# A change to a kernel

A Trainium2 kernel in Tile for eight cores. Each change is traced through the code before it is run; then its result is given, and at the end why.

## The inputs

From the reference program:

~~~python
kernel_name = 'mk_conv_preact_d1_conv_nchw768_a461b6'
_drawn_inputs = setup_float32
def setup_float32(seed: int = 0):
    np.random.seed(seed)
    _w = jnp.asarray
    def _rec_inputs():
        import jax
        import jax.numpy as jnp
        _gk = jax.random.key(0)
        x = -0.0001538 + 1 * jax.random.normal(jax.random.fold_in(_gk, 1), (8, 768, 32, 32), jnp.float32)
        return x
    x = _rec_inputs()
    def _L0_conv_setup():
        import jax, jax.numpy as jnp
        import numpy as np
        HEADS = 12
        key = jax.random.key(0)
        ks = jax.random.split(key, 5)
        B, C, H, W = (8, 768, 32, 32)
        s = 1.0 / np.sqrt(C)
        x = jax.random.normal(ks[0], (B, C, H, W), dtype=jnp.float32)
        Wq = jax.random.normal(ks[1], (C, C), dtype=jnp.float32) * s
        Wk = jax.random.normal(ks[2], (C, C), dtype=jnp.float32) * s
        Wv = jax.random.normal(ks[3], (C, C), dtype=jnp.float32) * s
        Wp = jax.random.normal(ks[4], (C, C), dtype=jnp.float32) * s
        return {'x': x, 'Wq': Wq, 'Wk': Wk, 'Wv': Wv, 'Wp': Wp}
    _L0_conv_all = _L0_conv_setup()
    _L0_conv_in = {k: v for k, v in _L0_conv_all.items() if k in ('Wq', 'Wk', 'Wv', 'Wp', )}
    del _L0_conv_all
    return {
        "x": x,
        "L0_conv_Wq": _L0_conv_in["Wq"],
        "L0_conv_Wk": _L0_conv_in["Wk"],
        "L0_conv_Wv": _L0_conv_in["Wv"],
        "L0_conv_Wp": _L0_conv_in["Wp"],
    }
def setup_float32(seed=0):
    import zlib
    import numpy as np
    out = dict(_drawn_inputs(seed))
    spreads = {}
    factors = {}
    for name, (base, spread) in spreads.items():
        noise = np.random.default_rng([zlib.crc32(name.encode()), seed]).standard_normal(out[name].shape)
        drawn = base * np.exp(spread * noise) if base else spread * noise
        out[name] = jnp.asarray(drawn.astype(out[name].dtype))
    for name, factor in factors.items():
        out[name] = (out[name] * factor).astype(out[name].dtype)
    return out
def setup_inputs():
    return {k: jnp.asarray(v).astype(jnp.bfloat16) for k, v in setup_float32(0).items()}
~~~

## The kernel

This version passes the check below.

~~~python
import ml_dtypes
import numpy as np
import concourse.bass as bass
import concourse.tile as tile
from concourse import mybir
from concourse.kernels.custom_comms.operand import get_peer_info
from concourse.libnrt import PhysicalAddress
from concourse.replica_groups import logical_to_physical_core_id
BF = mybir.dt.bfloat16
F32 = mybir.dt.float32
AF = mybir.ActivationFunctionType
ALU = mybir.AluOpType
ENG = mybir.EngineType
CHUNKS = [(0, 768), (768, 256)]
JP = 2
def input_shard_spec():
    return {"x": (("core_a", "core_b", "hbm"), None, None, None)}
def kernel(tc, ins, outs):
    nc = tc.nc
    xd = ins["x"].rearrange("o (p j) h w -> p (o j) (h w)", j=6)
    outd = outs[0].rearrange("b (p j) h w -> p b j (h w)", j=6)
    wd = {k: ins["L0_conv_W" + k] for k in "qkvp"}
    ident_d = nc.inline_tensor(np.eye(128).astype(ml_dtypes.bfloat16), name="ident_c")
    grp = np.kron(np.eye(32), np.full((4, 4), 1.0 / 24)).astype(np.float32)
    grp_d = nc.inline_tensor(grp, name="grp_c")
    from contextlib import ExitStack
    es = ExitStack()
    pers = es.enter_context(tc.sbuf_pool(name="pers", bufs=1))
    psS = es.enter_context(tc.psum_pool(name="psS", bufs=2))
    psV = es.enter_context(tc.psum_pool(name="psV", bufs=1))
    psM = es.enter_context(tc.psum_pool(name="psM", bufs=2))
    ptp = es.enter_context(tc.sbuf_pool(name="ptp", bufs=6))
    atp = es.enter_context(tc.sbuf_pool(name="atp", bufs=3))
    early = ExitStack()
    ep = early.enter_context(tc.sbuf_pool(name="early", bufs=1))
    x = pers.tile([128, 6, 1024], BF, name="x")
    ident = pers.tile([128, 128], BF, name="ident")
    G = pers.tile([128, 128], F32, name="G")
    kT = pers.tile([128, 6, 1024], BF, name="kT")
    qT = pers.tile([128, 6, 1024], BF, name="qT")
    V = pers.tile([128, 8, 12, 65], BF, name="V")
    aT = pers.tile([128, 6, 1024], BF, name="aT")
    WpT = pers.tile([128, 6, 768], BF, name="WpT")
    xn = ep.tile([128, 6, 1024], BF, name="xn")
    WT = {k: ep.tile([128, 6, 768], BF, name="WT" + k) for k in "qkv"}
    Wn = {k: ep.tile([128, 24, 192], BF, name="Wn" + k) for k in "kqvp"}
    def load_w(k, c0, c1, eng):
        for P in range(4):
            if k == "p":
                src = wd[k].rearrange("(C k) (ci P i) -> P k C ci i", k=32, P=4, i=32)[P]
                for ci in range(6):
                    eng.dma_start(out=Wn[k][32 * P : 32 * P + 32, c0:c1, 32 * ci : 32 * ci + 32], in_=src[:, c0:c1, ci, :])
            else:
                src = wd[k].rearrange("(C k) (P e) -> P k C e", k=32, P=4)[P]
                eng.dma_start(out=Wn[k][32 * P : 32 * P + 32, c0:c1, :], in_=src[:, c0:c1, :])
    load_w("k", 0, 4, nc.scalar)
    for j in range(6):
        nc.sync.dma_start(out=x[:, j, :], in_=xd[:, j, :])
    load_w("q", 0, 4, nc.scalar)
    nc.sync.dma_start(out=G[:], in_=grp_d[:, :])
    nc.sync.dma_start(out=ident[:], in_=ident_d[:, :])
    load_w("v", 0, 12, nc.sync)
    load_w("k", 4, 24, nc.sync)
    load_w("q", 4, 24, nc.sync)
    load_w("v", 12, 24, nc.sync)
    load_w("p", 0, 24, nc.sync)
    nc.gpsimd.memset(V[:, :, :, 64:65], 1.0)
    epst = pers.tile([128, 1], F32, name="epst")
    nc.gpsimd.memset(epst[:], 1e-5)
    warm = pers.tile([128, 1], F32, name="warm")
    nc.scalar.activation(warm[:], epst[:], AF.Sqrt)
    def wt_unit(k, t):
        def go():
            if k == "p":
                src = Wn[k][:, 4 * t : 4 * t + 4, :].rearrange("p C (j i) -> p j C i", j=6)
                dst = WpT
            else:
                src = Wn[k][:, 4 * t : 4 * t + 4, :].rearrange("p C (i j) -> p j C i", j=6)
                dst = WT[k]
            for j in range(6):
                nc.vector.transpose(dst[:, j, 128 * t : 128 * t + 128], src[:, j])
        return go
    DT, AT = (0, 1, 3, 4), (2, 5)
    st = pers.tile([128, 8, 6], F32, name="st")
    sa = pers.tile([128, 4], F32, name="sa")
    junk = ep.tile([128, 1024], BF, name="junk")
    for i, j in enumerate(DT):
        for h in range(2):
            nc.vector.bn_stats(st[:, 2 * i + h, :], x[:, j, 512 * h : 512 * h + 512])
    for i, j in enumerate(AT):
        nc.scalar.activation(junk[:], x[:, j, :], AF.Copy, accum_out=sa[:, i : i + 1])
        nc.scalar.activation(junk[:], x[:, j, :], AF.Square, accum_out=sa[:, 2 + i : 3 + i])
    mv = pers.tile([128, 2], F32, name="mv")
    nc.vector.bn_aggr(mv[:], st[:])
    m2 = pers.tile([128, 2], F32, name="m2")
    sb = pers.tile([128, 2], F32, name="sb")
    nc.vector.tensor_reduce(sb[:], sa[:].rearrange("p (s i) -> p s i", i=2), axis=mybir.AxisListType.X, op=ALU.add)
    nc.vector.tensor_scalar(sb[:], sb[:], 1.0 / 1024, None, op0=ALU.mult)
    nc.vector.scalar_tensor_tensor(mv[:, 1:2], mv[:, 0:1], mv[:, 0:1], mv[:, 1:2], op0=ALU.mult, op1=ALU.add)
    nc.vector.scalar_tensor_tensor(m2[:], mv[:], 4.0, sb[:], op0=ALU.mult, op1=ALU.add)
    gps = psV.tile([128, 2], F32, name="pv0")
    nc.tensor.matmul(gps[:], G[:], m2[:], start=True, stop=True)
    gs = pers.tile([128, 2], F32, name="gs")
    nc.vector.tensor_copy(gs[:], gps[:])
    nvar = pers.tile([128, 1], F32, name="nvar")
    nc.vector.scalar_tensor_tensor(nvar[:], gs[:, 0:1], gs[:, 0:1], gs[:, 1:2], op0=ALU.mult, op1=ALU.subtract)
    sd = pers.tile([128, 1], F32, name="sd")
    nc.scalar.activation(sd[:], nvar[:], AF.Sqrt, bias=epst[:], scale=-1.0)
    rstd = pers.tile([128, 1], F32, name="rstd")
    nc.vector.reciprocal(rstd[:], sd[:])
    nmr = pers.tile([128, 1], F32, name="nmr")
    nc.vector.scalar_tensor_tensor(nmr[:], gs[:, 0:1], -1.0, rstd[:], op0=ALU.mult, op1=ALU.mult)
    for j in range(6):
        if j in (2, 5):
            nc.scalar.activation(xn[:, j, :], x[:, j, :], AF.Identity, bias=nmr[:], scale=rstd[:])
        else:
            nc.vector.tensor_scalar(xn[:, j, :], x[:, j, :], gs[:, 0:1], rstd[:], op0=ALU.subtract, op1=ALU.mult)
    wt_unit("k", 0)()
    wt_unit("q", 0)()
    def qk_unit(k, dst, pair, n0, w):
        def go():
            pm = psM.tile([128, w], F32, name="mt")
            for j in range(6):
                nc.tensor.matmul(pm[:], WT[k][:, j, pair * 128 : pair * 128 + 128], xn[:, j, n0 : n0 + w], start=j == 0, stop=j == 5)
            nc.vector.tensor_copy(dst[:, pair, n0 : n0 + w], pm[:])
        return go
    def v_unit(half, mt):
        def go():
            pm = psM.tile([128, 6, 64], F32, name="mt")
            for j in range(6):
                nc.tensor.matmul(pm[:], xn[:, j, mt * 128 : mt * 128 + 128], WT["v"][:, j, half * 384 : half * 384 + 384], start=j == 0, stop=j == 5)
            nc.vector.tensor_copy(V[:, mt, half * 6 : half * 6 + 6, 0:64], pm[:])
        return go
    macros = []
    for c, (n0, w) in enumerate(CHUNKS):
        nbs = w // 128
        for pair in range(6):
            blocks = [(mt, nb) for mt in range(8) for nb in range(nbs)]
            slots = [blocks[i : i + 4] for i in range(0, len(blocks), 4)]
            for i in range(0, len(slots), 2):
                macros.append((c, pair, slots[i : i + 2], i == 0, i + 2 >= len(slots)))
    first = {}
    last = {}
    fmt = {}
    for i, (c, pair, sl, _, _) in enumerate(macros):
        for q in sl:
            for mt, nb in q:
                fmt.setdefault((c, pair, mt), i)
    for i, (c, pair, _, _, _) in enumerate(macros):
        first.setdefault((c, pair), i)
        last[(c, pair)] = i
    fillers = []
    def add(dl, ea, cost, fn):
        fillers.append((dl, len(fillers), ea, cost, fn))
    for t in range(3):
        add(0.05, 0, 0, wt_unit("v", t))
    for t in range(3, 6):
        add(first[(0, 3)] - 3, 0, 0, wt_unit("v", t))
    for t in range(1, 6):
        add(first[(0, t)] - 2, 0, 0, wt_unit("k", t))
        add(first[(0, t)] - 2, 0, 0, wt_unit("q", t))
    for mt in range(8):
        add(fmt[(0, 0, mt)] + 1, 0, 1180, v_unit(0, mt))
    for mt in range(8):
        add(fmt[(0, 3, mt)] + 1, 0, 1180, v_unit(1, mt))
    for pair in range(6):
        f = first[(0, pair)]
        if pair:
            add(f, 0, 1580, qk_unit("k", kT, pair, 0, 512))
            add(f, 0, 1580, qk_unit("q", qT, pair, 0, 512))
            add(f, 0, 1580, qk_unit("q", qT, pair, 512, 512))
        add(fmt[(0, pair, 4)], 0, 1580, qk_unit("k", kT, pair, 512, 512))
    fillers = fillers
    late = []
    attn = {}
    def tr_unit(c, pair):
        n0, w = CHUNKS[c]
        nbs = w // 128
        def go():
            pm = psM.tile([128, w], BF, name="mt")
            for nb in range(nbs):
                nc.tensor.transpose(pm[:, nb * 128 : nb * 128 + 128], attn[(c, pair)][:, nb, :], ident[:])
            nc.vector.tensor_copy(aT[:, pair, n0 : n0 + w], pm[:])
        return go
    for c, (n0, w) in enumerate(CHUNKS):
        for pair in range(6):
            e = last[(c, pair)] + 2.5
            add(e + 1, e, 66 * w / 128, tr_unit(c, pair))
    for t in range(6):
        add(first[(1, 0)] - 4 + 0.2 * t, 12, 0, wt_unit("p", t))
    state = {}
    def S_mms(k):
        c, pair, slots, _, _ = macros[k]
        n0, w = CHUNKS[c]
        for si, sl in enumerate(slots):
            sp = psS.tile([128, 2, 512], F32, name="S")
            runs = []
            for i, (mt, nb) in enumerate(sl):
                if runs and runs[-1][0] == mt:
                    runs[-1][3] += 1
                else:
                    runs.append([mt, nb, i, 1])
            for mt, nb, i, cnt in runs:
                for h in range(2):
                    r = slice(64 * h, 64 * h + 64)
                    nc.tensor.matmul(
                        sp[:, h, i * 128 : (i + cnt) * 128],
                        kT[r, pair, mt * 128 : mt * 128 + 128],
                        qT[r, pair, n0 + nb * 128 : n0 + (nb + cnt) * 128],
                        start=True, stop=True,
                    )
            pt = ptp.tile([128, 2, 512], BF, name="PT")
            nc.scalar.activation(pt[:], sp[:], AF.Exp, scale=0.125)
            state[(k, si)] = pt
    pvt = {}
    def PV_mms(k):
        c, pair, slots, isf, isl = macros[k]
        n0, w = CHUNKS[c]
        nbs = w // 128
        if isf:
            pvt[0] = psV.tile([128, nbs, 65], F32, name="pv0")
            pvt[1] = psV.tile([128, nbs, 65], F32, name="pv1")
        for si, sl in enumerate(slots):
            pt = state.pop((k, si))
            for i, (mt, nb) in enumerate(sl):
                for h in range(2):
                    nc.tensor.matmul(
                        pvt[h][:, nb, :],
                        pt[:, h, i * 128 : i * 128 + 128],
                        V[:, mt, 2 * pair + h, :],
                        start=(mt == 0 and nb == 0), stop=(mt == 7 and nb == nbs - 1),
                        skip_group_check=True,
                    )
        if isl:
            at = atp.tile([128, nbs, 128], BF, name="attn")
            for h in range(2):
                rc = atp.tile([128, nbs, 1], F32, name="rc%d" % h)
                nc.vector.reciprocal(rc[:], pvt[h][:, :, 64:65])
                nc.vector.tensor_tensor(at[:, :, 64 * h : 64 * h + 64], pvt[h][:, :, 0:64], rc[:].to_broadcast([128, nbs, 64]), op=ALU.mult)
            attn[(c, pair)] = at
    def run_fillers(k, force=False):
        pass
    opened = {}
    def proj_unit(c, j, n0, w, ot, jj, off):
        def go():
            pm = psM.tile([128, w], F32, name="mt")
            for ci in range(6):
                nc.tensor.matmul(pm[:], WpT[:, ci, j : 768 : 6], aT[:, ci, n0 : n0 + w], start=ci == 0, stop=ci == 5)
            nc.vector.tensor_tensor(ot[:, jj, off : off + w], pm[:], x[:, j, n0 : n0 + w], op=ALU.add)
        return go
    ms = tc.manual_schedule(engines={ENG.PE, ENG.Activation})
    ms.__enter__()
    qk_unit("k", kT, 0, 0, 512)()
    qk_unit("q", qT, 0, 0, 512)()
    qk_unit("q", qT, 0, 512, 512)()
    NM = len(macros)
    order = sorted(fillers)
    total = sum(f[3] for f in order)
    nph1 = first[(1, 0)]
    done_cost = 0.0
    def pump(k, lim, budget):
        used = 0.0
        while order:
            f = None
            for g in order:
                if g[2] <= k:
                    f = g
                    break
            if f is None:
                break
            if f[0] > lim and used >= budget:
                break
            order.remove(f)
            f[4]()
            used += f[3]
        return used
    ph1_cost = sum(f[3] for f in order if f[0] < nph1 + 1)
    for k in range(nph1):
        if k > 0:
            pass
        S_mms(k)
        if k > 0:
            PV_mms(k - 1)
        rem = sum(f[3] for f in order if f[0] < nph1)
        pump(k, k + 1, rem / (nph1 - k))
    pump(nph1, nph1, 0)
    early.close()
    lp = es.enter_context(tc.sbuf_pool(name="late", bufs=1))
    otp = es.enter_context(tc.sbuf_pool(name="otp", bufs=1))
    pieces = []
    for c, (n0, w) in enumerate(CHUNKS):
        for j0 in range(0, 6, JP):
            rv = lp.tile([128, 7, JP * w], BF, name="rv_%d_%d" % (c, j0))
            ot = otp.tile([128, JP, w], BF, name="ot_%d_%d" % (c, j0))
            pieces.append((c, j0, rv, ot))
    def add_proj(c):
        n0, w = CHUNKS[c]
        e = last[(c, 5)] + 3.5
        for c2, j0, rv, ot in pieces:
            if c2 != c:
                continue
            for jj in range(JP):
                for o in range(0, w, 512):
                    ww = min(512, w - o)
                    order.append((NM + 1, 10000 + len(order), e, 6 * ww * 0.513, proj_unit(c, j0 + jj, n0 + o, ww, ot, jj, o)))
    add_proj(0)
    order.sort()
    for k in range(nph1, NM):
        S_mms(k)
        PV_mms(k - 1)
        rem = sum(f[3] for f in order if f[2] < NM)
        pump(k, k + 1, rem / (NM - k))
    PV_mms(NM - 1)
    pump(NM + 10, NM + 10, 0)
    add_proj(1)
    pump(NM + 10, NM + 10, 0)
    ms.__exit__(None, None, None)
    with tc.collective(replica_groups=[list(range(8))], shared_outs=[p[2][:] for p in pieces], sems=len(pieces)) as cc:
        for arm in tc.SwitchCoreId([ENG.Pool, ENG.SP], n=128):
            r = arm.logical % 8
            base = arm.logical - r
            pas = [PhysicalAddress.from_phys(logical_to_physical_core_id(base + i, arm.node_id_4), node_id=arm.node_id_4) for i in range(8)]
            if r == 0:
                cc.wait_entry_barrier(synchronizes=[p[2][:] for p in pieces])
                infos = [get_peer_info(pas[i], pas[0]) for i in range(1, 8)]
                tot = sum(bin(i.peer_dma_mask).count("1") for i in infos)
                for i, (c, j0, rv, ot) in enumerate(pieces):
                    n0, w = CHUNKS[c]
                    for jj in range(JP):
                        nc.sync.dma_start(out=outd[:, 0, j0 + jj, n0 : n0 + w], in_=ot[:, jj, :])
                    cc.wait_inc(cc.sems[i], tot, acquire=[rv[:]])
                    for jj in range(JP):
                        nc.sync.dma_start(out=outd[:, 1:8, j0 + jj, n0 : n0 + w], in_=rv[:, :, jj * w : (jj + 1) * w])
            else:
                pi = get_peer_info(pas[r], pas[0])
                for i, (c, j0, rv, ot) in enumerate(pieces):
                    cc.remote_dma(rv[:, r - 1, :], ot[:].rearrange("p j n -> p (j n)"), remote_sem=cc.sems[i], pid=pi.peer_pid, routing_id=pi.peer_routing_id, dma_engine_mask=pi.peer_dma_mask)
    es.close()
~~~

## The check

Each version is built for the chip and then run in the instruction-level simulator with its race detector on. The run must end, and the outputs must be finite and agree with the reference within bounds. A version can fail by a data race, a semaphore race, a deadlock, NaN or inf, wrong values, a read of memory that it has not written, or a refusal by the build. The simulator fills memory that was never written with NaN and refuses most reads of bytes that still belong to an earlier tile. Tile gives a tile its slot at its first write; tiles of one tag take their slots in the order in which the code first writes them, while other ready work may be reordered; a deadlock over slots is found when the kernel is built.

## Change 1, to the kernel above

~~~diff
--- before.py
+++ after.py
@@ -12,7 +12,7 @@
 ALU = mybir.AluOpType
 ENG = mybir.EngineType
 CHUNKS = [(0, 768), (768, 256)]
-JP = 2
+JP = 1
 def input_shard_spec():
     return {"x": (("core_a", "core_b", "hbm"), None, None, None)}
 def kernel(tc, ins, outs):
@@ -53,22 +53,23 @@
             else:
                 src = wd[k].rearrange("(C k) (P e) -> P k C e", k=32, P=4)[P]
                 eng.dma_start(out=Wn[k][32 * P : 32 * P + 32, c0:c1, :], in_=src[:, c0:c1, :])
-    load_w("k", 0, 4, nc.scalar)
+    Wf = {k: ep.tile([128, 768], BF, name="Wf" + k) for k in "kq"}
+    nc.sync.dma_start(out=ident[:], in_=ident_d[:, :])
     for j in range(6):
         nc.sync.dma_start(out=x[:, j, :], in_=xd[:, j, :])
-    load_w("q", 0, 4, nc.scalar)
+    for k in "kq":
+        nc.sync.dma_start(out=Wf[k][:], in_=wd[k][0:128, :])
     nc.sync.dma_start(out=G[:], in_=grp_d[:, :])
-    nc.sync.dma_start(out=ident[:], in_=ident_d[:, :])
     load_w("v", 0, 12, nc.sync)
     load_w("k", 4, 24, nc.sync)
     load_w("q", 4, 24, nc.sync)
     load_w("v", 12, 24, nc.sync)
     load_w("p", 0, 24, nc.sync)
     nc.gpsimd.memset(V[:, :, :, 64:65], 1.0)
-    epst = pers.tile([128, 1], F32, name="epst")
-    nc.gpsimd.memset(epst[:], 1e-5)
+    wup = pers.tile([128, 1], F32, name="wup")
+    nc.gpsimd.memset(wup[:], 0.0)
     warm = pers.tile([128, 1], F32, name="warm")
-    nc.scalar.activation(warm[:], epst[:], AF.Sqrt)
+    nc.scalar.activation(warm[:], wup[:], AF.Exp)
     def wt_unit(k, t):
         def go():
             if k == "p":
@@ -80,7 +81,7 @@
             for j in range(6):
                 nc.vector.transpose(dst[:, j, 128 * t : 128 * t + 128], src[:, j])
         return go
-    DT, AT = (0, 1, 3, 4), (2, 5)
+    DT, AT = (0, 2, 4, 5), (1, 3)
     st = pers.tile([128, 8, 6], F32, name="st")
     sa = pers.tile([128, 4], F32, name="sa")
     junk = ep.tile([128, 1024], BF, name="junk")
@@ -90,12 +91,17 @@
     for i, j in enumerate(AT):
         nc.scalar.activation(junk[:], x[:, j, :], AF.Copy, accum_out=sa[:, i : i + 1])
         nc.scalar.activation(junk[:], x[:, j, :], AF.Square, accum_out=sa[:, 2 + i : 3 + i])
+    for k in "kq":
+        pm = psM.tile([128, 6, 128], BF, name="mt")
+        for j in range(6):
+            nc.tensor.transpose(pm[:, j, :], Wf[k][:, j:768:6], ident[:])
+        nc.scalar.activation(WT[k][:, :, 0:128], pm[:], AF.Copy)
+    sb = pers.tile([128, 2], F32, name="sb")
+    nc.vector.tensor_reduce(sb[:], sa[:].rearrange("p (s i) -> p s i", i=2), axis=mybir.AxisListType.X, op=ALU.add)
+    nc.vector.tensor_scalar(sb[:], sb[:], 1.0 / 1024, None, op0=ALU.mult)
     mv = pers.tile([128, 2], F32, name="mv")
     nc.vector.bn_aggr(mv[:], st[:])
     m2 = pers.tile([128, 2], F32, name="m2")
-    sb = pers.tile([128, 2], F32, name="sb")
-    nc.vector.tensor_reduce(sb[:], sa[:].rearrange("p (s i) -> p s i", i=2), axis=mybir.AxisListType.X, op=ALU.add)
-    nc.vector.tensor_scalar(sb[:], sb[:], 1.0 / 1024, None, op0=ALU.mult)
     nc.vector.scalar_tensor_tensor(mv[:, 1:2], mv[:, 0:1], mv[:, 0:1], mv[:, 1:2], op0=ALU.mult, op1=ALU.add)
     nc.vector.scalar_tensor_tensor(m2[:], mv[:], 4.0, sb[:], op0=ALU.mult, op1=ALU.add)
     gps = psV.tile([128, 2], F32, name="pv0")
@@ -104,10 +110,9 @@
     nc.vector.tensor_copy(gs[:], gps[:])
     nvar = pers.tile([128, 1], F32, name="nvar")
     nc.vector.scalar_tensor_tensor(nvar[:], gs[:, 0:1], gs[:, 0:1], gs[:, 1:2], op0=ALU.mult, op1=ALU.subtract)
-    sd = pers.tile([128, 1], F32, name="sd")
-    nc.scalar.activation(sd[:], nvar[:], AF.Sqrt, bias=epst[:], scale=-1.0)
+    nc.vector.tensor_scalar(nvar[:], nvar[:], -1.0, 1e-5, op0=ALU.mult, op1=ALU.add)
     rstd = pers.tile([128, 1], F32, name="rstd")
-    nc.vector.reciprocal(rstd[:], sd[:])
+    nc.gpsimd.tensor_scalar(rstd[:], nvar[:], 1e-5, -0.5, op0=ALU.max, op1=ALU.pow)
     nmr = pers.tile([128, 1], F32, name="nmr")
     nc.vector.scalar_tensor_tensor(nmr[:], gs[:, 0:1], -1.0, rstd[:], op0=ALU.mult, op1=ALU.mult)
     for j in range(6):
@@ -115,8 +120,6 @@
             nc.scalar.activation(xn[:, j, :], x[:, j, :], AF.Identity, bias=nmr[:], scale=rstd[:])
         else:
             nc.vector.tensor_scalar(xn[:, j, :], x[:, j, :], gs[:, 0:1], rstd[:], op0=ALU.subtract, op1=ALU.mult)
-    wt_unit("k", 0)()
-    wt_unit("q", 0)()
     def qk_unit(k, dst, pair, n0, w):
         def go():
             pm = psM.tile([128, w], F32, name="mt")
@@ -187,7 +190,7 @@
             e = last[(c, pair)] + 2.5
             add(e + 1, e, 66 * w / 128, tr_unit(c, pair))
     for t in range(6):
-        add(first[(1, 0)] - 4 + 0.2 * t, 12, 0, wt_unit("p", t))
+        add(first[(1, 0)] - 14 + 2 * t, 12, 0, wt_unit("p", t))
     state = {}
     def S_mms(k):
         c, pair, slots, _, _ = macros[k]
@@ -250,8 +253,13 @@
         return go
     ms = tc.manual_schedule(engines={ENG.PE, ENG.Activation})
     ms.__enter__()
-    qk_unit("k", kT, 0, 0, 512)()
-    qk_unit("q", qT, 0, 0, 512)()
+    pk = psM.tile([128, 512], F32, name="mt")
+    pq = psM.tile([128, 512], F32, name="mt")
+    for j in (0, 1, 2, 3, 4, 5):
+        nc.tensor.matmul(pk[:], WT["k"][:, j, 0:128], xn[:, j, 0:512], start=j == 0, stop=j == 5)
+        nc.tensor.matmul(pq[:], WT["q"][:, j, 0:128], xn[:, j, 0:512], start=j == 0, stop=j == 5)
+    nc.vector.tensor_copy(kT[:, 0, 0:512], pk[:])
+    nc.scalar.activation(qT[:, 0, 0:512], pq[:], AF.Copy)
     qk_unit("q", qT, 0, 512, 512)()
     NM = len(macros)
     order = sorted(fillers)
@@ -295,7 +303,7 @@
             pieces.append((c, j0, rv, ot))
     def add_proj(c):
         n0, w = CHUNKS[c]
-        e = last[(c, 5)] + 3.5
+        e = last[(c, 5)] + 2
         for c2, j0, rv, ot in pieces:
             if c2 != c:
                 continue
~~~

### Trace

1. Hunks in order.
 - `JP = 1`: twelve pieces instead of six, each with `rv` [128,7,w] and `ot` [128,1,w], and twelve collective semaphores.
 - Loads: `Wf` (two [128,768] bf16 tiles in `ep`) takes rows 0:128 of Wk and Wq. The loads of `Wn["k"][:, 0:4]` and `Wn["q"][:, 0:4]` go, and `ident` is loaded earlier.
 - Warm-up: `epst` becomes `wup`, and Sqrt becomes Exp.
 - Statistics: `DT` and `AT` are redistributed. Six PE transposes per weight go into an "mt" bank, then ACT copies them to `WT[k][:, :, 0:128]`. The `sb` lines move up.
 - rstd: a max/pow on GpSimd replaces Sqrt and reciprocal.
 - `wt_unit("k", 0)` and `wt_unit("q", 0)` go.
 - `wt_unit("p", t)` deadlines become `first[(1, 0)] - 14 + 2 * t`.
 - The first k and q units become interleaved groups `pk` and `pq`.
 - `add_proj`: `e = last[(c, 5)] + 2` instead of `+ 3.5`.

2. JP. For c=0 the loop gives j0 = 0..5, so `rv` is 7·768·2 = 10752 bytes and `ot` is 1536. For c=1 they are 3584 and 512. Totals: `rv` 6·(10752+3584) = 86016, `ot` 12288, the same sums as with JP=2. The remote source `p j n -> p (j n)` is [128,w], and `rv[:, r - 1, :]` is [128,w]. On core 0, `rv[:, :, jj * w : (jj + 1) * w]` with jj=0 covers all of w. Each piece has its own `cc.sems[i]`, with i running 0..11 on both sides and `sems=len(pieces)`. Shapes and counts agree.

3. Space. `pers` is about 72 KB, `ptp` 12288, `atp` 4800. `early` is 12288 + 27648 + 36864 + 2048 + 3072 = 81920, and `late` plus `otp` is 98304. The larger phase is about 188 KB in decimal, against about 208 KiB usable. It fits with room to spare.

4. Are the removed `Wn` bytes still read? `wt_unit(k, t)` reads `Wn[k][:, 4t:4t+4]`. For k and q the remaining calls come from `for t in range(1, 6)`, so chunks 0:4 have no reader. `WT["k"][:, :, 0:128]` now has the ACT copy as writer. Value: x has channel c = 6p + j, and `Wf[k][:, j:768:6]` holds W[e, 6p+j], whose transpose is [p, e], the layout the old path also made. `pm` is [128,6,128] bf16, 1536 bytes, inside one 2 KiB bank. The Trainium skill says a transpose of 2-byte elements pairs slots into 4-byte words; each output here starts at a multiple of 256 bytes with 128 unit-step elements, so every element lands at its own address. Each transpose clears the bank's bits only, and nothing accumulates there. This place is sound.

5. rstd. `nvar` = mean² − E[x²]; the new line makes it −nvar + 1e-5, that is variance plus epsilon. GpSimd then takes max with 1e-5 and power −0.5. Both operands are in SBUF, which GpSimd may access, and the input is positive. `rstd` is written before `nmr` reads it. `epst` has no reader left. `wup` is memset before the Exp reads it. Legality of `pow` on GpSimd cannot be read from the printed lines; the Trainium skill does not say.

6. Statistics. DT has four tiles, filling all eight `st` rows, and AT has two, filling `sa` columns 0..3. `mv * 4.0 + sb` is still a sum of six per-tile moments, scaled by 1/24 over groups of four partitions. `xn` is normalised for all six j in any case. `sb` is now reduced earlier, still after its ACT writers in program order.

7. `pk` and `pq`: two "mt" tiles with `bufs=2`, in separate banks, so each group's `start` clears only its own bank. Can the next `qk_unit` allocation block? It needs `pk` freed by the DVE copy or `pq` by the ACT copy, which need only the twelve matmuls before them. ACT runs the `pq` copy ahead of the first Exp in its written order. No cycle appears.

8. `wt_unit("p", t)`: deadlines 22..32 with earliest 12. All are issued in phase one, before any projection, so `WpT` is complete in time.

9. `add_proj`. Question: can a projection now be issued ahead of the transpose that fills its input? c=0 has 8·6 = 48 blocks, 12 slots and 6 macros per pair, so indices 0..35; `last[(0,5)]` = 35 and `nph1` = 36. c=1 has 16 blocks, 4 slots and 2 macros per pair, so 36..47 and `NM` = 48. `tr_unit(0, 5)` has e = 35 + 2.5 = 37.5 and deadline 38.5. Projections for c=0 now have e = 37 and deadline 49.

10. Run the pumps. `pump(36, 36, 0)` empties everything due by 36; `tr_unit(0, 4)` has e 31.5 and deadline 32.5, so it is already out. `tr_unit(0, 5)` stays, since 37.5 > 36.
 At k=36 no entry has `g[2] <= k`, so nothing is issued.
 At k=37, `S_mms(37)` and `PV_mms(36)` are issued. `rem` is 396 (the c=0 transpose) + 5·132 (c=1 transposes with e below 48) + 6·(1576 + 788), about 15240. The budget is 15240/11, about 1385. The search reaches `tr_unit(0, 5)` first, but 37.5 <= 37 is false. The c=1 transposes start at 39.5. The first projection has 37 <= 37, so it is chosen. The guard `if f[0] > lim and used >= budget` has 49 > 38 but 0 >= 1385 false, so the unit runs.
 That unit is `proj_unit(0, 0, 0, 512, ...)`; its cost 1576 then stops the pump. At k=38 the transpose is eligible and is issued.

11. What that unit reads: `aT[:, ci, n0 : n0 + w]` for ci 0..5, columns 0:512. The only writer of `aT[:, 5, 0:768]` is `nc.vector.tensor_copy(aT[:, pair, n0 : n0 + w], pm[:])` inside `tr_unit(0, 5)`, traced one trip later. Could Tile order the read after that copy? Dependencies follow the traced order, so the later write becomes a write-after-read, and PE is under `manual_schedule`, which keeps the projection's matmuls ahead of that transpose. `aT` lives in `pers` with one buffer and its own name, so nothing wrote those bytes earlier. With the old offset e was 38.5, eligible only at k=39, after the forced transpose at k=38.

12. The rest of `add_proj`: `add_proj(1)` comes after `pump(NM + 10, NM + 10, 0)` has drained `tr_unit(1, 5)`, so c=1 is unaffected. Only the first c=0 piece suffers, since the second projection follows the k=38 transpose.

13. Weighing. The early projection is fixed by Python list order, so it occurs on every schedule and on all eight cores. The ci=5 matmul takes in never-written SBUF. NaN would follow into `ot` for piece 0, but the unwritten read is met first. No build refusal, race or deadlock was found elsewhere. Forecast: failure by a read of `aT[:, 5, 0:512]` before it is written.

Verdict before the run: it reads memory that it has not written, or goes out of bounds (chance of passing: 3 in 100).

### Result

The version was refused by the build.

~~~text
AssertionError: tensor_scalar on nc.gpsimd: op0=max and op1=pow must each be one of bypass, add, subtract, mult, max, min, is_equal, is_gt, is_ge, is_le, is_lt, the Pool engine's TENSOR_SCALAR op set (neuron-cc: NCC_IXCG966 "Instruction engine check failed (Pool)"; a bit-vector op pair is a Vector-engine-only form there, NCC_IBIR766). not_equal and the bit-vector ops run on nc.vector.tensor_scalar; divide, pow, mod and abs_max on neither engine's tensor_scalar
~~~

## Trying a fix

The build stops at `nc.gpsimd.tensor_scalar(rstd[:], nvar[:], 1e-5, -0.5, op0=ALU.max, op1=ALU.pow)`. In the message `op0=max` is in the Pool set and `op1=pow` is not; pow is on neither engine's tensor_scalar, so moving the line to `nc.vector` fails too. The change brought that line in for Sqrt and reciprocal; step 5 left its legality open. A repair must give (variance + 1e-5)^-0.5 without pow or Sqrt: clamp on Vector, then Ln and Exp with scale -0.5 on ScalarE. No other printed line uses pow. Steps 9 to 11 show a second slip behind the refusal: with `+ 2`, e is 37, so a projection is issued at k=37 before `tr_unit(0, 5)`, eligible from 37.5. An offset of 3 puts both at k=38.

~~~diff
--- before.py
+++ after.py
@@ -113,5 +113,8 @@
     nc.vector.tensor_scalar(nvar[:], nvar[:], -1.0, 1e-5, op0=ALU.mult, op1=ALU.add)
     rstd = pers.tile([128, 1], F32, name="rstd")
-    nc.gpsimd.tensor_scalar(rstd[:], nvar[:], 1e-5, -0.5, op0=ALU.max, op1=ALU.pow)
+    nc.vector.tensor_scalar(nvar[:], nvar[:], 1e-5, None, op0=ALU.max)
+    lnv = pers.tile([128, 1], F32, name="lnv")
+    nc.scalar.activation(lnv[:], nvar[:], AF.Ln)
+    nc.scalar.activation(rstd[:], lnv[:], AF.Exp, scale=-0.5)
     nmr = pers.tile([128, 1], F32, name="nmr")
     nc.vector.scalar_tensor_tensor(nmr[:], gs[:, 0:1], -1.0, rstd[:], op0=ALU.mult, op1=ALU.mult)
@@ -304,5 +307,5 @@
     def add_proj(c):
         n0, w = CHUNKS[c]
-        e = last[(c, 5)] + 2
+        e = last[(c, 5)] + 3
         for c2, j0, rv, ot in pieces:
             if c2 != c:
~~~

Ln reads a value of at least 1e-5 and Exp of minus half of it gives `rstd`, so no pow remains. At k=38 the transpose has deadline 38.5 against 49, so `pump` issues it before any projection, and `aT[:, 5, 0:512]` is written first. `lnv` adds 32 bytes per partition. Left over are the accuracy of Ln and Exp, small beside bf16, and a fault hidden so far, such as in the twelve collective pieces. Passing is likely. Chance of passing: 87 in 100.

The patched version passed the check.

The run confirms that the patched version builds and passes; it was not run on a chip. The patch cures the refusal. "without pow or Sqrt" is too strong: the Sqrt and reciprocal of the first kernel are legal. The clamp leaves GpSimd, and the projections gain one trip, not two. Lowering `+ 2.5` for `tr_unit` to `+ 2` is another place. No run tested the offset hunk alone.

## Why change 1 failed

The builder checks both operations of a Pool `tensor_scalar` against a fixed set while the kernel is being built, so the order that `pump` and `add_proj` produce was never run. The rule comes from the message. Before the change these lines were safe because the square root was a ScalarE activation and the inverse a Vector `reciprocal`; neither is a `tensor_scalar` power.

On a chip. The build refuses this version, so no program exists and nothing reaches a chip.

The trace in hindsight. Step 5 visited the deciding line and left it open: "Legality of `pow` on GpSimd cannot be read from the printed lines". It checked memory and sign, then moved on, and step 13 turned the open point into "No build refusal, race or deadlock was found elsewhere". Its forecast of an unwritten read, repeated in the verdict, was not the failure that came. The line was a new operation on a new engine, replacing a Sqrt and a reciprocal that the passing kernel used; that unresolved legality should have outranked any run-time fault, since a refusal comes first.

The second fault, steps 9 to 12, recounts correctly, but no run showed it. In the patched version the c=0 projections have e = 38, and `tr_unit(0, 5)`, eligible at the same k=38, has deadline 38.5. That sorts before 49, so the transpose is issued first, after `PV_mms(35)` filled its input at k=36.

To carry over. When a change adds a `tensor_scalar`, gives it a new operation or moves it to another engine, check each of op0 and op1 against that engine's `tensor_scalar` operation set before following any schedule; `pow` is in neither the Pool nor the Vector set.
